# A change to a kernel

A Trainium2 kernel in raw Bass. Each change is traced through the code before it is run; then its result is given, and at the end why.

## The inputs

The reference program's inputs, by name, type and shape:

~~~text
x: float32 [1250, 512]
src: int32 [41250]
dst: int32 [41250]
edge_attr_512: float32 [41250, 512]
L0_gnn_virt_h: float32 [1, 512]
L0_gnn_virt_edge_index: int32 [2, 1]
L0_gnn_Wq: float32 [512, 512]
L0_gnn_Wk: float32 [512, 512]
L0_gnn_Wv: float32 [512, 512]
L0_gnn_bn_gamma: float32 [512]
L0_gnn_bn_beta: float32 [512]
L0_mix_w_qkv: float32 [512, 1536]
L0_mix_w_out: float32 [512, 512]
L0_mix_b_out: float32 [512]
L0_ffn_gate_w: float32 [8, 512]
L0_ffn_w1: float32 [8, 512, 128]
L0_ffn_b1: float32 [8, 128]
L0_ffn_w2: float32 [8, 128, 512]
L0_ffn_b2: float32 [8, 512]
L0_ffn_sw1: float32 [512, 512]
L0_ffn_sb1: float32 [512]
L0_ffn_sw2: float32 [512, 512]
L0_ffn_sb2: float32 [512]
L1_gnn_Wm: float32 [512, 512]
L1_gnn_bm: float32 [512]
L1_gnn_Wu: float32 [512, 1024]
L1_gnn_bu: float32 [512]
L1_gnn_gamma: float32 [512]
L1_gnn_beta: float32 [512]
L1_mix_qkv_w: float32 [1536, 512]
L1_mix_qkv_b: float32 [1536]
L1_mix_out_w: float32 [512, 512]
L1_mix_out_b: float32 [512]
L1_mix_ln_gamma: float32 [512]
L1_mix_ln_beta: float32 [512]
L1_ffn_attn_w: float32 [512, 1]
L1_ffn_attn_b: float32 [1]
L1_ffn_gate_w: float32 [512, 8]
L1_ffn_gate_b: float32 [8]
L1_ffn_w1: float32 [8, 512, 256]
L1_ffn_b1: float32 [8, 256]
L1_ffn_w2: float32 [8, 256, 512]
L1_ffn_b2: float32 [8, 512]
~~~

## The kernel

This version passes the check below. Parts that the changes do not touch are left out, as marked.

~~~python
import concourse.bass as bass
from concourse import mybir
from contextlib import ExitStack
import numpy as np
F32 = mybir.dt.float32
F32R = mybir.dt.float32r
BF16 = mybir.dt.bfloat16
FP16 = mybir.dt.float16
I32 = mybir.dt.int32
U32 = mybir.dt.uint32
U16 = mybir.dt.uint16
ALU = mybir.AluOpType
ACT = mybir.ActivationFunctionType
AX = mybir.AxisListType
ds = bass.ds
N = 1250
D = 512
E = 41250
H = 8
DH = D // H
P = 125
NT = N // P
NP = NT // 2
KT = D // 128
# ... lines 25 to 29 left out
CH = G * GC
# ... lines 31 to 33 left out
class Kernel:
    def __init__(self, nc, ctx):
        self.nc, self.ctx = nc, ctx
        self.banks = ctx.enter_context(nc.psum_tensor("banks", [128, 8, 512], F32))
        self.sems = []
    def sem(self, name):
        self.sems.append(self.nc.alloc_semaphore(name=name))
        return self.sems[-1]
# ... lines 42 to 45 left out
    def keep(self, name, shape, dt):
        return self.ctx.enter_context(self.nc.sbuf_tensor(name, shape, dt))
def edge_phase(k, src, dst, edge_attr, counts, esum_d, deg, ident, ident_in, x_in, x, stats):
    nc = k.nc
    ctx = ExitStack()
    with ctx:
        def sb(name, shape, dt):
            return ctx.enter_context(nc.sbuf_tensor(name, shape, dt))
# ... lines 54 to 99 left out
        s_tre = k.sem("s_tre")
        banks = k.banks
        block = ctx.enter_context(nc.Block())
# ... lines 103 to 204 left out
        def _(pe):
# ... lines 206 to 238 left out
            for t in range(NT):
                r0, r1 = pairs_of_visits(pe, t)
                if t >= 2:
                    pe.wait_ge(s_tre, t - 1)
# ... lines 243 to 252 left out
        def _(act):
            act.dma_start(ident[:, :], ident_in).then_inc(s_const, 16)
            act.dma_start(x[:, 0, :], x_in[0:P, :]).then_inc(s_x[0], 16)
            for t in range(NT):
                s = t % 2
                act.wait_ge(s_fin, t + 1)
                act.sem_inc(s_use[NS - 1], UP)
                if t >= 2:
                    act.wait_ge(s_ste[s], t // 2 * 16)
                act.copy(es[:, s, :], banks[:P, 4 * s + 3, :]).then_inc(s_es, 1)
                act.copy(deg[:, t:t + 1], banks[:P, 4 * s + 2, N - 2 * SW:N - 2 * SW + 1])
                act.copy(ct[:, :].rearrange("p (b f) -> p b f", b=3), banks[:P, 4 * s:4 * s + 3, 0:SW]).then_inc(s_ct, 1)
                if t + 1 < NT:
                    act.dma_start(x[:, t + 1, :], x_in[(t + 1) * P:(t + 2) * P, :]).then_inc(s_x[1 - s], 16)
                act.wait_ge(s_es, t + 1)
                act.dma_start(esum_d[t], es[:, s, :]).then_inc(s_ste[s], 16)
                act.wait_ge(s_tr, t + 1)
                act.copy(counts[:, t, 0:8, :].rearrange("p (b a) f -> p b (a f)", b=2),
                         banks[:P, 4 * s:4 * s + 2, 0:4 * P])
                act.copy(counts[:, t, 8:NT, :].rearrange("p a f -> p (a f)"),
                         banks[:P, 4 * s + 2, 0:2 * P]).then_inc(s_tre, 1)
            stats.root(act)
class Weights:
    def __init__(self, k, sb, name, pieces, stages=2):
        self.pieces, self.stages = [], stages
        for dram, hi, lo in pieces:
            rows = min(max(1, STAGE // hi.shape[-1]), hi.shape[1])
            self.pieces += [((dram, r, rows), hi[:, r:r + rows], lo[:, r:r + rows])
                            for r in range(0, hi.shape[1], rows)] if len(hi.shape) == 3 else [((dram, 0, 0), hi, lo)]
        self.stage = sb(f"{name}_stage", [128, stages, STAGE], F32)
        self.s_in = [k.sem(f"s_{name}_w_in{b}") for b in range(stages)]
        self.s_hi = k.sem(f"s_{name}_w_hi")
        self.s_lo = k.sem(f"s_{name}_w_lo")
    def view(self, n):
        hi = self.pieces[n][1]
        rows, size = hi.shape[0], hi.free_size()
        flat = self.stage[:rows, n % self.stages, 0:size]
        return flat if len(hi.shape) == 2 else flat.rearrange("p (a b) -> p a b", b=hi.shape[-1])
    def load(self, sp, *chosen, first=0, last=None):
        for n, ((dram, r, rows), _, _) in list(enumerate(self.pieces))[first:last]:
            if n >= self.stages:
                sp.wait_ge(self.s_lo, n - self.stages + 1)
            if callable(dram):
                dram = dram(*chosen)
            if rows:
                dram = dram[:, r:r + rows]
            sp.dma_start(self.view(n), dram).then_inc(self.s_in[n % self.stages], 16)
    def high(self, act):
        for n, (_, hi, _) in enumerate(self.pieces):
            act.wait_ge(self.s_in[n % self.stages], 16 * (n // self.stages + 1))
            act.copy(hi, self.view(n)).then_inc(self.s_hi, 1)
    def low(self, dve):
        for n, (_, hi, lo) in enumerate(self.pieces):
            dve.wait_ge(self.s_hi, n + 1)
            dve.tensor_tensor(lo, self.view(n), hi.bitcast(F32), ALU.subtract).then_inc(self.s_lo, 1)
    def split(self, pool):
        for n, (_, hi, lo) in enumerate(self.pieces):
            pool.wait_ge(self.s_in[n % self.stages], 16 * (n // self.stages + 1))
            pool.tensor_copy(hi, self.view(n)).then_inc(self.s_hi, 1)
            pool.wait_ge(self.s_hi, n + 1)
            pool.tensor_tensor(lo, self.view(n), hi.bitcast(F32), ALU.subtract).then_inc(self.s_lo, 1)
    def wait(self, pe, pieces=None):
        pe.wait_ge(self.s_lo, pieces or len(self.pieces))
def product(pe, out, lhs, rhs, at, terms, first=True, last=True):
    n = 0
    for term in terms:
        for a, b in ((0, 0), (0, 1), (1, 0)):
            l, r = at(lhs[a], rhs[b], term)
            n += 1
            ins = pe.matmul(out, l, r, start=first and n == 1, stop=last and n == 3 * len(terms))
    return ins
class Normed:
    def __init__(self, k, sb, name, x, mean, rstd, ident, bank, affine=None):
        self.k, self.x, self.mean, self.rstd, self.ident, self.bank = k, x, mean, rstd, ident, bank
# ... lines 327 to 335 left out
    def parts(self):
        return self.hi, self.lo
# ... lines 338 to 352 left out
    def transposes(self, pe, i):
        for h in range(2):
            pe.wait_ge(self.s_xn, 2 * i + h + 1)
            for c in range(KT):
                ins = pe.transpose(self.k.banks[:, self.bank + h, c * P:(c + 1) * P],
                                   self.xn[:, h, c * 128:(c + 1) * 128], self.ident[:P, :P])
            ins.then_inc(self.s_xt, 1)
    def psum(self, h):
        return self.k.banks[:, self.bank + h, 0:KT * P].rearrange("p (c n) -> p c n", n=P)
    def high(self, act, i, used=None, value=0, step=0, halves=(0, 1)):
        for h in halves:
            act.wait_ge(self.s_xt, 2 * i + h + 1)
            if used is not None:
                act.wait_ge(used, value + step * h)
            act.copy(self.hi[:, :, h, :], self.psum(h)).then_inc(self.s_hi, 1)
    def low(self, dve, i):
        for h in range(2):
            dve.wait_ge(self.s_xt, 2 * i + h + 1)
            dve.wait_ge(self.s_hi, 2 * i + h + 1)
            dve.tensor_tensor(self.lo[:, :, h, :], self.psum(h), self.hi[:, :, h, :].bitcast(F32),
                              ALU.subtract).then_inc(self.s_lo, 1)
    def wait(self, pe, i):
        pe.wait_ge(self.s_lo, 2 * i + 2)
def half_of(h):
    return lambda xt, w, c: (xt[:, c, h, :], w[:, c, :])
def feature_tile(f):
    return lambda w, xt, c: (w[:, c, f * 128:(f + 1) * 128], xt[:, c, :, :].rearrange("p h n -> p (h n)"))
def chain(eng, sem, start=0):
# ... lines 381 to 386 left out
class Stats:
    def __init__(self, k, sb, name, x, mean, rstd, again=None):
        self.x, self.mean, self.rstd, self.again = x, mean, rstd, again
# ... lines 390 to 396 left out
    def tile(self, dve, t, landed=None):
        if landed is not None:
            dve.wait_ge(landed, t * 16 + 16)
        dve.bn_stats(flat(self.stats, t), flat(self.x, t)).then_inc(self.s_bn, 1)
# ... lines 401 to 403 left out
    def finish(self, dve):
        mean, rstd, again, mv, var = self.mean, self.rstd, self.again, self.mv, self.var
# ... lines 406 to 414 left out
        if again is not None:
            link(dve.tensor_tensor(var[:, 0, :], rstd[:, :], rstd[:, :], ALU.mult))
# ... lines 417 to 419 left out
            link(dve.reciprocal(again[:, :], var[:, 1, :]))
            link(dve.tensor_tensor(again[:, :], again[:, :], rstd[:, :], ALU.mult))
    def root(self, act):
        act.wait_ge(self.s_st, 2)
        act.activation(self.var[:, 1, :], self.var[:, 0, :], ACT.Sqrt).then_inc(self.s_sq, 1)
        if self.again is not None:
            act.wait_ge(self.s_st, 6)
            act.activation(self.var[:, 1, :], self.var[:, 0, :], ACT.Sqrt).then_inc(self.s_sq, 1)
# ... lines 428 to 480 stand in the diff
                        ins = product(pe, banks[:P, 4 + h, :], xt.parts(), wv, half_of(h), range(KT))
                        ins.then_inc(s_vp, 1)
# ... lines 483 to 704 stand in the diff
    with ExitStack() as ctx:
        def sb(nm, shape, dt):
            return ctx.enter_context(nc.sbuf_tensor(f"{name}_{nm}", shape, dt))
        def sem(nm):
            return k.sem(f"s_{name}_{nm}")
        kvw = [sb(f"kvw{a}", [128, KT, D], F32R) for a in range(2)]
        ks8 = [sb(f"ks8{a}", [128, KT, H], F32R) for a in range(2)]
        sel = sb("sel", [H, KT, 128], F32R)
        wq = [sb(f"wq{a}", [128, KT, D], F32R) for a in range(2)]
        bq = sb("bq", [128, KT], F32)
        rows = sb("rows", [P, 5, D], F32)
        s_row = sem("row")
        gb = (rows[:, 3, :], rows[:, 4, :]) if affine else None
        bias = qkv_b is not None
        var = sb("var", [P, D], F32) if norm else None
        with ExitStack() as inner:
            def sbi(nm, shape, dt):
                return inner.enter_context(nc.sbuf_tensor(nm, shape, dt))
            wk = [sbi(f"{name}_wk{a}", [128, KT, D], F32R) for a in range(2)]
            wv = [sbi(f"{name}_wv{a}", [128, KT, D], F32R) for a in range(2)]
# ... lines 725 to 728 left out
            late = Weights(k, sbi, f"{name}l", [
# ... lines 730 to 734 left out
            kh, kl, vh, vl = (sbi(f"{name}_{nm}", [P, 2, D], F32R) for nm in ("kh", "kl", "vh", "vl"))
            vf = sbi(f"{name}_vf", [P, 2, D], F32) if bias else None
            kb = sbi(f"{name}_kb", [P, 2, D], F32) if bias else None
            ones = sbi(f"{name}_ones", [P, 2], F32)
# ... lines 739 to 745 left out
            s_kp, s_vp = sem("kp"), sem("vp")
            s_kb, s_vb = sem("kb"), sem("vb")
            s_ke, s_kf = sem("ke"), sem("kf")
            s_kh, s_kl, s_vh, s_vl = sem("kh"), sem("kl"), sem("vh"), sem("vl")
            s_kv = sem("kv")
            s_one, s_f, s_w, s_wh = sem("one"), sem("f"), sem("w"), sem("wh")
# ... lines 752 to 785 left out
            def _(pool):
                pool.memset(ones[:, :], 1.0).then_inc(s_one, 1)
                late.split(pool)
                if norm:
                    pool.sem_inc(s_ba, 1)
                    pool.memset(sums_sq[:, :], 0.0).then_inc(s_ba, 1)
                    with pool.Fori(0, NP) as i:
                        for h in range(2):
                            pool.wait_ge(s_ba, 2 * i + h + 2)
                            pool.wait_ge(s_bs, 2 * i + h + 1)
                            pool.tensor_tensor(sums_sq[:, :], sums_sq[:, :], sq[:, h, :], ALU.add).then_inc(s_ba, 1)
            @block.tensor
            def _(pe):
# ... lines 799 to 821 left out
                def sums(i):
                    for h in range(2):
                        pe.wait_ge(s_kl, 2 * i + h + 1)
                        pe.wait_ge(s_vl, 2 * i + h + 3)
                        for j in range(KT):
                            c = slice(128 * j, 128 * (j + 1))
                            for a, b in ((vh, kh), (vh, kl), (vl, kh)):
                                pe.matmul(banks[:, 6, c], a[:, h, c], b[:, h, c], start=False, stop=False,
                                          skip_group_check=True)
# ... lines 831 to 955 left out
        xt = Normed(k, sb, f"{name}q", x, mean, rstd, ident, 0, gb)
# ... lines 957 to 959 left out
        s_qp, s_qe, s_qf, s_qh, s_ql = sem("qp"), sem("qe"), sem("qf"), sem("qh"), sem("ql")
        s_z = sem("z")
# ... lines 962 to 965 left out
        s_o, s_t, s_y, s_b, s_ab = sem("o"), sem("t"), sem("y"), sem("b"), sem("ab")
        block = ctx.enter_context(nc.Block())
# ... lines 968 to 1110 left out
def flat(a, t):
    return a[:, ds(t, 1), :].rearrange("p a f -> p (a f)")
def plain(a, b, c):
    return a[:, c, :], b[:, c, :]
def experts_phase(k, x, mean, rstd, ident, sel, gate_w, w1, sw1, w2, sw2, b1_cols, b2_rows):
    nc, banks = k.nc, k.banks
    EX, FT = 8, 12
    with ExitStack() as ctx:
        def sb(nm, shape, dt):
            return ctx.enter_context(nc.sbuf_tensor(f"moe_{nm}", shape, dt))
        def sem(nm):
            return k.sem(f"s_moe_{nm}")
# ... lines 1123 to 1134 left out
        late = Weights(k, sb, "moel", [
            (w2.rearrange("e p f -> p e f"), v2[0][:, 0:EX], v2[1][:, 0:EX]),
            (sw2.rearrange("(c p) f -> p c f", p=128), v2[0][:, EX:], v2[1][:, EX:])])
        xt = Normed(k, sb, "moex", x, mean, rstd, ident, 0)
# ... lines 1139 to 1155 left out
        s_r = sem("r")
        s_p = sem("p")
# ... lines 1158 to 1160 left out
        s_y = sem("y")
        block = ctx.enter_context(nc.Block())
# ... lines 1163 to 1165 left out
        def _(sp):
            sp.dma_start(b1[:, :], b1_cols).then_inc(s_bl, 16)
            sp.dma_start(hp[0:EX, :, :].rearrange("p a b -> p (a b)"), sel[:, 0:4 * P]).then_inc(s_bl, 16)
            sp.dma_start(hr[0:EX, :, :].rearrange("p a b -> p (a b)"), sel[:, 4 * P:8 * P]).then_inc(s_bl, 16)
            sp.dma_start(g1[0:EX, 0:2, :, :].rearrange("p a b c -> p (a b c)")[:, 0:EX * 128 - 8 * P],
                         sel[:, 8 * P:EX * 128]).then_inc(s_bl, 16)
            w.load(sp)
            late.load(sp)
        @block.gpsimd
        def _(pool):
            pool.iota(iota8[:, :], [[1, EX]], base=0, channel_multiplier=0,
                      allow_small_or_imprecise_dtypes=True).then_inc(s_c0, 1)
            late.split(pool)
# ... lines 1179 to 1221 left out
        def _(act):
# ... lines 1223 to 1226 left out
            with act.Fori(0, NP) as i:
                act.wait_ge(s_gs, LINKS * i + 2)
                act.activation(g1[:, 1], g1[:, 0], ACT.Exp).then_inc(s_ge, 1)
                for q in range(FT + 1):
                    if q < FT:
# ... lines 1232 to 1234 left out
                        act.activation(hr[:, q % 2, :], banks[:, 2 + q % 3, 0:2 * P], ACT.Relu,
                                       bias=b1[:, f:f + 1]).then_inc(s_r, 1)
# ... lines 1237 to 1320 left out
def graph_phase(k, x, y, mean, rstd, ident, deg, counts_d, esum_d, wm, wu, bias_rows, gamma, beta):
    nc, banks = k.nc, k.banks
    with ExitStack() as ctx:
        def sb(nm, shape, dt):
            return ctx.enter_context(nc.sbuf_tensor(f"gn_{nm}", shape, dt))
        def sem(nm):
            return k.sem(f"s_gn_{nm}")
# ... lines 1328 to 1332 left out
        late = Weights(k, sb, "gnl", [(wu.rearrange("(c p) f -> p c f", p=128), wus[0][:], wus[1][:])], stages=1)
# ... lines 1334 to 1336 left out
        cin = sb("cin", [P, NT, P], U16)
# ... lines 1338 to 1341 left out
        at = [sb(f"at{a}", [128, KT, 2, P], F32R) for a in range(2)]
        gt = sb("gt", [2, 2, P], F32R)
        mt = [sb(f"mt{a}", [128, KT, 2, P], F32R) for a in range(2)]
        xt = Normed(k, sb, "gnx", x, mean, rstd, ident, 0)
# ... lines 1346 to 1352 left out
        s_in = [sem(f"in{a}") for a in range(2)]
# ... lines 1354 to 1357 left out
        s_at = sem("at")
# ... lines 1359 to 1365 left out
        s_ln, s_sq, s_f1, s_f2 = sem("ln"), sem("sq"), sem("f1"), sem("f2")
        block = ctx.enter_context(nc.Block())
        def tile_of(eng, n):
            return n % NT if isinstance(n, int) else eng.snap(nc.s_assert_within(n % NT, 0, NT - 1))
        @block.sync
        def _(sp):
            def load(n):
                t = tile_of(sp, n)
                sp.wait_ge(s_cl, n + 1)
                sp.dma_start(cin[:, :, :], counts_d[ds(t, 1), :, :, :].rearrange("t p a d -> (t p) a d")).then_inc(s_in[0], 16)
                sp.wait_ge(s_e1, n + 1)
                sp.dma_start(ein[:, :], esum_d[ds(t, 1), :, :].rearrange("t p f -> (t p) f")).then_inc(s_in[1], 16)
            load(0)
            w.load(sp)
            late.load(sp, last=2)
            load(1)
            late.load(sp, first=2, last=4)
            load(2)
            late.load(sp, first=4)
            late.wait(sp)
            sp.dma_start(row[:, 0, :], gamma.partition_broadcast(P)).then_inc(s_row, 16)
            sp.dma_start(row[:, 1, :], beta.partition_broadcast(P)).then_inc(s_row, 16)
            with sp.Fori(0, NP) as i:
                load(2 * i + 3)
# ... lines 1390 to 1393 left out
        def _(pool):
            late.split(pool)
            pool.wait_ge(s_row, 32)
            with pool.Fori(0, NT) as t:
                pool.tensor_tensor(flat(y, t), flat(y, t), row[:, 1, :], ALU.add).then_inc(s_yb, 1)
        @block.tensor
        def _(pe):
# ... lines 1401 to 1408 left out
            pe.sem_inc(s_ag, 1)
            pe.sem_inc(s_at, 2)
            pe.sem_inc(s_mp, 1)
# ... lines 1412 to 1577 left out
def pooled_phase(k, x, mean, rstd, ident, attn_w, attn_b, gate_w, gate_b, w1, b1_cols, w2, b2, out):
    nc, banks = k.nc, k.banks
    EX, HT, TOP = 8, 2, 2
    with ExitStack() as ctx:
        def sb(nm, shape, dt):
            return ctx.enter_context(nc.sbuf_tensor(f"po_{nm}", shape, dt))
        def sem(nm):
            return k.sem(f"s_po_{nm}")
        chosen = sb("chosen", [1, TOP], I32)
        gcol = sb("gcol", [P, TOP], F32)
        ones = sb("ones", [P, 128], F32)
        with ExitStack() as inner:
            def sbi(nm, shape, dt):
                return inner.enter_context(nc.sbuf_tensor(f"po_{nm}", shape, dt))
# ... lines 1592 to 1614 left out
            def _(sp):
                sp.dma_start(aw[:, :], attn_w.partition_broadcast(P)).then_inc(s_in, 16)
                sp.dma_start(ab[:, :], attn_b.partition_broadcast(P)).then_inc(s_in, 16)
                sp.dma_start(gw[:, :, :], gate_w.rearrange("(c p) e -> p c e", p=128)).then_inc(s_in, 16)
                sp.dma_start(gb[:, :], gate_b.partition_broadcast(1)).then_inc(s_in, 16)
# ... lines 1620 to 1690 left out
            def _(act):
                stats.root(act)
                act.wait_ge(s_s, 5)
                act.activation(sc[:, 1, :], sc[:, 0, :], ACT.Exp, bias=top[:P, 1:2]).then_inc(s_e, 1)
                act.wait_ge(s_s, 10)
                act.activation(r1[:, 2], r1[:, 1], ACT.Exp).then_inc(s_ge, 1)
# ... lines 1697 to 1719 left out
        pieces = []
# ... lines 1721 to 1728 left out
        xt = Normed(k, sb, "pox", x, mean, rstd, ident, 0)
# ... lines 1730 to 1732 left out
        s_b1, s_one = sem("b1"), sem("one")
# ... lines 1734 to 1739 left out
        s_y = sem("y")
        block = ctx.enter_context(nc.Block())
        @block.sync
        def _(sp):
            e = [sp.value_load(chosen[0:1, j:j + 1], min_val=0, max_val=EX - 1) for j in range(TOP)]
            for j in range(TOP):
                sp.dma_start(b1[:, j * HT:(j + 1) * HT], b1_cols[ds(e[j], 1)].rearrange("a p f -> (a p) f"))\
                  .then_inc(s_b1, 16)
            w.load(sp, e)
            with sp.Fori(0, NT) as t:
                sp.wait_ge(s_y, TOP * t + TOP + 2)
                sp.dma_start(out[ds(t * P, P), :], flat(x, t)).then_inc(s_out, 16)
            sp.wait_ge(s_out, NT * 16)
# ... lines 1753 to 1775 left out
        def _(act):
# ... lines 1777 to 1780 left out
            with act.Fori(0, NP) as i:
                for f in range(FT):
                    act.wait_ge(s_h, FT * i + f + 1)
                    act.wait_ge(s_hl, FT * i + f + 1)
                    act.activation(hf[:, f % 2, :], banks[:, 2 + f % 2, 0:2 * P], ACT.Gelu,
                                   bias=b1[:, f:f + 1]).then_inc(s_f, 1)
                    act.wait_ge(s_f, FT * i + f + 1)
                    act.copy(ht[0][:, f, :, :].rearrange("p h n -> p (h n)"), hf[:, f % 2, :]).then_inc(s_hh, 1)
                xt.high(act, i + 1, s_h, FT * i + FT)
                for n in range(2 * TOP):
                    act.wait_ge(s_o, 2 * TOP * i + n + 1)
                    act.wait_ge(s_y, 2 * TOP * i + n + 1)
                    act.activation(eo[:, n % 2, :], banks[:P, 4 + n % 2, :], ACT.Gelu).then_inc(s_g, 1)
        @block.vector
        def _(dve):
            dve.sem_inc(s_hl, 2)
            dve.sem_inc(s_y, 2)
            dve.memset(one_r[:, :].bitcast(F32), 1.0).then_inc(s_one, 1)
# ... lines 1799 to 1801 left out
            with dve.Fori(0, NP) as i:
                xt.rows(dve, i + 1)
                for f in range(FT):
                    dve.wait_ge(s_hh, FT * i + f + 1)
                    dve.tensor_tensor(ht[1][:, f, :, :].rearrange("p h n -> p (h n)"), hf[:, f % 2, :],
                                      ht[0][:, f, :, :].bitcast(F32).rearrange("p h n -> p (h n)"),
                                      ALU.subtract).then_inc(s_hl, 1)
                xt.low(dve, i + 1)
                for n in range(2 * TOP):
                    h, j = divmod(n, TOP)
                    t = 2 * i + h
                    dve.wait_ge(s_g, 2 * TOP * i + n + 3)
                    if j:
                        dve.wait_ge(s_y, 2 * TOP * i + n + 2)
                    dve.scalar_tensor_tensor(flat(x, t), eo[:, n % 2, :], gcol[:, j:j + 1], flat(x, t), ALU.mult,
                                             ALU.add).then_inc(s_y, 1)
def graph_transformer(nc, x_in, src, dst, edge_attr, ident_in, mask_in, head_cols, head_rows, sel_in, mean_in,
                      wq, wk, wv, bn_gamma, bn_beta, mix0_wqkv, mix0_wout, mix0_bout,
                      f0_gate, f0_w1, f0_sw1, f0_w2, f0_sw2, f0_b1, f0_b2,
                      gn_wm, gn_wu, gn_bias, gn_gamma, gn_beta,
                      mix1_wqkv, mix1_b, mix1_bq, mix1_wout, mix1_bout, mix1_gamma, mix1_beta,
                      f1_attn_w, f1_attn_b, f1_gate_w, f1_gate_b, f1_w1, f1_b1, f1_w2, f1_b2, out):
    counts_d = nc.dram_tensor("edge_counts", [NT, P, NT, P], U16).ap()
    esum_d = nc.dram_tensor("edge_sums", [NT, P, D], F32).ap()
    with ExitStack() as ctx:
        k = Kernel(nc, ctx)
        ident = k.keep("ident", [128, 128], F32)
        mean = k.keep("mean", [P, NT], F32)
        rstd = k.keep("rstd", [P, NT], F32)
        again = k.keep("again", [P, NT], F32)
# ... lines 1832 to 1845 stand in the diff
            x, y = y, x
            experts_phase(k, x, mean, rstd, ident, sel_in, f0_gate, f0_w1, f0_sw1, f0_w2, f0_sw2, f0_b1, f0_b2)
            k.clear()
            mix_phase(k, "mix1", x, y, mean, again, ident, mask_in, head_cols, head_rows, mix1_wqkv, mix1_b, mix1_bq, mix1_wout, mix1_bout,
                      affine=(mix1_gamma, mix1_beta), base=(mean, rstd))
            graph_phase(k, x, y, mean, rstd, ident, deg, counts_d, esum_d, gn_wm, gn_wu, gn_bias, gn_gamma, gn_beta)
            pooled_phase(k, y, mean, rstd, ident, f1_attn_w, f1_attn_b, f1_gate_w, f1_gate_b, f1_w1, f1_b1, f1_w2, f1_b2, out)
# ... lines 1853 to 1902 left out
~~~

## The check

Each version is built for the chip and then run in the instruction-level simulator with its race detector on. The run must end, and the outputs must be finite and agree with the reference within bounds. A version can fail by a data race, a semaphore race, a deadlock, NaN or inf, wrong values, a read of memory that it has not written, or a refusal by the build. The simulator fills memory that was never written with NaN and refuses most reads of bytes that still belong to an earlier tile.

## Change 1, to the kernel above

~~~diff
--- before.py
+++ after.py
@@ -428,53 +428,53 @@
 def attention_phase(k, x, y, mean, rstd, counts, counts_d, ident, Wq, Wk, Wv):
     nc = k.nc
     banks = k.banks
+    HP = H // 2
+    QW = HP * 2 * P
     with ExitStack() as ctx:
         def sb(name, shape, dt):
             return ctx.enter_context(nc.sbuf_tensor(name, shape, dt))
-        kst = sb("kst", [128, H, N], F32R)
-        vs = sb("vs", [P, NT, H, DH + 1], F32)
-        wq = [sb(f"wq_s{a}", [128, KT, D], F32R) for a in range(2)]
+        kh = sb("kh", [128, HP, N], F32R)
+        kl = sb("kl", [128, HP, N], F32R)
+        vs = sb("vs", [P, NT, D], F32)
+        qraw = y[:, :, :].rearrange("p (i t) f -> p i (t f)", t=2)
         with ExitStack() as inner:
             def sbi(name, shape, dt):
                 return inner.enter_context(nc.sbuf_tensor(name, shape, dt))
             wk = [sbi(f"wk_s{a}", [128, KT, D], F32R) for a in range(2)]
+            wq = [sbi(f"wq_s{a}", [128, KT, D], F32R) for a in range(2)]
             wv = [sbi(f"wv_s{a}", [128, KT, D], F32R) for a in range(2)]
             w = Weights(k, sbi, "akv", [(src.rearrange("(c p) f -> p c f", p=128), t[0][:], t[1][:])
-                                        for src, t in ((Wk, wk), (Wv, wv))], stages=3)
-            late = Weights(k, sbi, "aq", [(Wq.rearrange("(c p) f -> p c f", p=128), wq[0][:], wq[1][:])])
+                                        for src, t in ((Wk, wk), (Wq, wq), (Wv, wv))], stages=3)
             xt = Normed(k, sbi, "akv", x, mean, rstd, ident, 0)
             s_stc = k.sem("s_akv_stc")
-            s_one = k.sem("s_akv_one")
-            s_kp = k.sem("s_akv_kp")
+            s_fp = k.sem("s_akv_fp")
             s_kh = k.sem("s_akv_kh")
             s_kl = k.sem("s_akv_kl")
+            s_qc = k.sem("s_akv_qc")
             s_vp = k.sem("s_akv_vp")
             s_vc = k.sem("s_akv_vc")
             block = inner.enter_context(nc.Block())
-            rows = ((0, 64), (64, 128))
-            def kcols(i):
-                return ds(i * 2 * P, 2 * P)
+            def fbank(a):
+                return banks[:, (2, 3, 6, 7)[a], 0:2 * P]
             @block.sync
             def _(sp):
                 w.load(sp)
-                late.load(sp)
                 sp.dma_start(counts_d.rearrange("t p a d -> p t a d"), counts[:, :, :, :]).then_inc(s_stc, 16)
                 sp.wait_ge(s_stc, 16)
-            @block.gpsimd
-            def _(pool):
-                pool.memset(vs[:, :, :, DH:DH + 1], 1.0).then_inc(s_one, 1)
-                late.split(pool)
             @block.tensor
             def _(pe):
                 xt.transposes(pe, 0)
-                w.wait(pe, len(w.pieces) // 2)
                 with pe.Fori(0, NP) as i:
                     xt.wait(pe, i)
+                    w.wait(pe, 2)
+                    for a in range(HP):
+                        pe.wait_ge(s_qc, HP * i + a + 1)
+                        product(pe, fbank(a), wk, xt.parts(), feature_tile(a), range(KT)).then_inc(s_fp, 1)
                     xt.transposes(pe, i + 1)
-                    for a in range(4):
-                        pe.wait_ge(s_kl, 4 * i + a + 1)
-                        product(pe, banks[:, 2 + a % 2, 0:2 * P], wk, xt.parts(), feature_tile(a),
-                                range(KT)).then_inc(s_kp, 1)
+                    w.wait(pe, 4)
+                    for a in range(HP):
+                        pe.wait_ge(s_kl, HP * i + a + 1)
+                        product(pe, fbank(a), wq, xt.parts(), feature_tile(a), range(KT)).then_inc(s_fp, 1)
                     w.wait(pe)
                     for h in range(2):
                         pe.wait_ge(s_vc, 2 * i + h + 1)
@@ -483,222 +483,203 @@
             @block.scalar
             def _(act):
                 act.sem_inc(s_vc, 2)
+                act.sem_inc(s_qc, HP)
                 xt.high(act, 0)
                 w.high(act)
-                act.wait_ge(s_one, 1)
                 with act.Fori(0, NP) as i:
-                    for a in range(4):
-                        act.wait_ge(s_kp, 4 * i + a + 1)
-                        for e, (r0, r1) in enumerate(rows):
-                            ins = act.copy(kst[r0:r1, 2 * a + e, kcols(i)], banks[r0:r1, 2 + a % 2, 0:2 * P])
-                        ins.then_inc(s_kh, 1)
+                    for a in range(HP):
+                        act.wait_ge(s_fp, 2 * HP * i + a + 1)
+                        act.copy(kh[:, a, ds(i * 2 * P, 2 * P)], fbank(a)).then_inc(s_kh, 1)
+                    for a in range(HP):
+                        act.wait_ge(s_fp, 2 * HP * i + HP + a + 1)
+                        act.copy(qraw[:, ds(i, 1), a * 2 * P:(a + 1) * 2 * P].rearrange("p i n -> p (i n)"),
+                                 fbank(a)).then_inc(s_qc, 1)
                     for h in range(2):
                         act.wait_ge(s_vp, 2 * i + h + 1)
-                        act.copy(vs[:, ds(2 * i + h, 1), :, 0:DH].rearrange("p a h d -> p (a h) d"),
-                                 banks[:P, 4 + h, :].rearrange("p (h d) -> p h d", d=DH)).then_inc(s_vc, 1)
+                        act.copy(flat(vs, 2 * i + h), banks[:P, 4 + h, :]).then_inc(s_vc, 1)
                         xt.high(act, i + 1, s_vp, 2 * i + 1, 1, (h,))
             @block.vector
             def _(dve):
-                dve.sem_inc(s_kl, 2)
                 xt.rows(dve, 0)
                 xt.low(dve, 0)
                 w.low(dve)
                 with dve.Fori(0, NP) as i:
                     xt.rows(dve, i + 1)
-                    for a in range(4):
-                        dve.wait_ge(s_kh, 4 * i + a + 1)
-                        for e, (r0, r1) in enumerate(rows):
-                            q0, q1 = rows[1 - e]
-                            ins = dve.tensor_tensor(kst[q0:q1, 2 * a + e, kcols(i)], banks[r0:r1, 2 + a % 2, 0:2 * P],
-                                                    kst[r0:r1, 2 * a + e, kcols(i)].bitcast(F32), ALU.subtract)
-                        ins.then_inc(s_kl, 1)
+                    for a in range(HP):
+                        cols = ds(i * 2 * P, 2 * P)
+                        dve.wait_ge(s_kh, HP * i + a + 1)
+                        dve.tensor_tensor(kl[:, a, cols], fbank(a), kh[:, a, cols].bitcast(F32),
+                                          ALU.subtract).then_inc(s_kl, 1)
                     xt.low(dve, i + 1)
         UNITS = NT // 2
-        SR, ER, PR, AHEAD = 4, 4, 4, 4
-        NU = H * UNITS
-        QU = 2 * UNITS
-        HG = H // 2
-        qh = sb("qh", [128, H, 2 * P], F32R)
-        ql = sb("ql", [128, H, 2 * P], F32R)
-        er = sb("er", [P, ER, 2, 2 * P], F32)
-        pr = sb("pr", [P, PR, 2, 2 * P], F32)
-        so = sb("so", [DH + 1, 2, 2 * P], F32)
-        zr = sb("zr", [P, 2, 2, HG], F32)
-        on = sb("on", [P, 2, D // 2], F32)
-        xt = Normed(k, sb, "att", x, mean, rstd, ident, 0)
-        s_qp = k.sem("s_qp")
+        NU = HP * UNITS
+        TOTAL = NP * NU
+        AHEAD, RING = 3, 5
+        HI = float(np.exp(np.float32(5.0)))
+        qh = sb("qh", [128, 2, QW], F32R)
+        ql = sb("ql", [128, 2, QW], F32R)
+        er = sb("er", [P, RING, 2, 4 * P], F32)
+        so = sb("so", [128, 2, 4 * P], F32)
+        zr = sb("zr", [P, 2, 2, 4], F32)
+        ones = sb("ones", [P, 32], F32)
+        zsel = sb("zsel", [128, 2], F32)
+        five = sb("five", [P, 2], F32)
+        s_c = k.sem("s_c")
         s_qh = k.sem("s_qh")
         s_ql = k.sem("s_ql")
         s_s = k.sem("s_s")
+        s_r = k.sem("s_r")
         s_e = k.sem("s_e")
-        s_c = k.sem("s_c")
         s_p = k.sem("s_p")
         s_av = k.sem("s_av")
         s_so = k.sem("s_so")
         s_ot = k.sem("s_ot")
+        s_z = k.sem("s_z")
+        s_y = k.sem("s_y")
         s_on = k.sem("s_on")
-        s_n = k.sem("s_n")
-        s_y = k.sem("s_y")
         block = ctx.enter_context(nc.Block())
-        rows = ((0, 64), (64, 128))
-        LO, HI = float(np.exp(np.float32(-5.0))), float(np.exp(np.float32(5.0)))
+        def place(n):
+            i, m = divmod(n, NU)
+            p, u = divmod(m, UNITS)
+            return i, p, u
+        @block.gpsimd
+        def _(pool):
+            pool.memset(five[:, 0:1], 5.0)
+            pool.memset(five[:, 1:2], -5.0)
+            pool.memset(ones[:, :], 1.0)
+            pool.memset(zsel[:, :], 0.0).then_inc(s_c, 1)
+            pool.wait_ge(s_c, 1)
+            for g in range(4):
+                pool.memset(zsel[32 * g:32 * g + 1, g // 2:g // 2 + 1], 1.0).then_inc(s_c, 1)
         @block.tensor
         def _(pe):
-            def q_product(i, a):
-                pe.wait_ge(s_ql, 4 * i + a + 1)
-                product(pe, banks[:, 2, 0:2 * P], wq, xt.parts(), feature_tile(a), range(KT)).then_inc(s_qp, 1)
-            def scores(i, n):
-                h, u = divmod(n, UNITS)
-                if n % QU == 0:
-                    pe.wait_ge(s_ql, 4 * i + n // QU + 2)
-                pe.wait_ge(s_e, NU * i + n + 1)
+            def scores(n):
+                i, p, u = place(n)
+                if n % NU == 0:
+                    pe.wait_ge(s_ql, i + 1)
+                if n >= 2:
+                    pe.wait_ge(s_r, n - 1)
+                cols_q = slice(p * 2 * P, (p + 1) * 2 * P)
                 for j in range(2):
                     cols = slice((2 * u + j) * P, (2 * u + j + 1) * P)
-                    out = banks[:P, 4 + n % SR, j * 2 * P:(j + 1) * 2 * P]
-                    pe.matmul(out, kst[:, h, cols], qh[:, h, :], start=True, stop=False)
-                    ins = pe.matmul(out, kst[:, h, cols], ql[:, h, :], start=False, stop=True)
+                    for m, (a, b) in enumerate(((kh, qh), (kh, ql), (kl, qh))):
+                        for e in range(2):
+                            r = slice(64 * e, 64 * e + 64)
+                            ins = pe.matmul(banks[:P, 4 + n % 2 * 2 + e, j * 2 * P:(j + 1) * 2 * P], a[r, p, cols],
+                                            b[r, i % 2, cols_q], start=m == 0, stop=m == 2)
                 ins.then_inc(s_s, 1)
-            def back(i, h):
-                if h == 0:
-                    xt.wait(pe, i + 1)
-                if h == HG:
-                    pe.wait_ge(s_on, 2 * i + 2)
-                pe.wait_ge(s_so, H * i + h + 3)
+            def values(n):
+                i, p, u = place(n)
+                if u == 0 and HP * i + p >= 2:
+                    pe.wait_ge(s_on, HP * i + p - 1)
+                pe.wait_ge(s_p, 2 * n + 2)
+                out = banks[:, 2 + p % 2, :]
+                for j in range(2):
+                    for g in range(4):
+                        e, col = g // 2, DH * 2 * p + 32 * g
+                        pe.matmul(out[32 * g:32 * g + 32, 0:2 * P], vs[:, 2 * u + j, col:col + 32],
+                                  er[:, n % RING, e, j * 2 * P:(j + 1) * 2 * P], start=u == 0 and j == 0,
+                                  stop=u == UNITS - 1 and j == 1)
+                for g in range(4):
+                    e, j = divmod(g, 2)
+                    ins = pe.matmul(out[32 * g:32 * g + 32, 2 * P:4 * P], ones[:, :],
+                                    er[:, n % RING, e, j * 2 * P:(j + 1) * 2 * P], start=u == 0, stop=u == UNITS - 1)
+                ins.then_inc(s_av, 1)
+            def back(n):
+                i, p, _ = place(n)
+                q = HP * i + p
+                pe.wait_ge(s_so, q + 1)
+                if q:
+                    pe.wait_ge(s_on, q)
                 for g in range(2):
-                    ins = pe.transpose(banks[:P, g, h % HG * (DH + 1):(h % HG + 1) * (DH + 1)],
-                                       so[:, h % 2, g * P:(g + 1) * P], ident[:DH + 1, :DH + 1])
+                    pe.transpose(banks[:P, g, 128 * p:128 * p + 128], so[:, p % 2, g * P:(g + 1) * P], ident[:, :])
+                for g in range(2):
+                    ins = pe.matmul(banks[:P, 2 + p % 2, 4 * P + 2 * g:4 * P + 2 * g + 2],
+                                    so[:, p % 2, (2 + g) * P:(3 + g) * P], zsel[:, :], start=True, stop=True)
                 ins.then_inc(s_ot, 1)
-            pe.sem_inc(s_av, PR)
-            xt.transposes(pe, 0)
-            xt.wait(pe, 0)
-            for a in range(4):
-                q_product(0, a)
+            pe.wait_ge(s_c, 5)
             for n in range(AHEAD):
-                scores(0, n)
-            with pe.Fori(0, NP) as i:
-                for n in range(NU):
-                    h, u = divmod(n, UNITS)
-                    if n + AHEAD < NU:
-                        scores(i, n + AHEAD)
-                    else:
-                        scores(i + 1, n + AHEAD - NU)
-                    if n == 3:
-                        pe.wait_ge(s_on, 2 * i + 1)
-                        xt.transposes(pe, i + 1)
-                    pe.wait_ge(s_p, NU * i + n + 1 + ER)
-                    if u == 0:
-                        pe.wait_ge(s_so, H * i + h + 1)
-                        if h % 2 == 0:
-                            pe.wait_ge(s_ql, 4 * i + h // 2 + 5)
-                    for j in range(2):
-                        ins = pe.matmul(banks[:DH + 1, 2 + h % 2, 0:2 * P], vs[:, 2 * u + j, h, :], pr[:, n % PR, j, :],
-                                        start=u == 0 and j == 0, stop=u == UNITS - 1 and j == 1)
-                    ins.then_inc(s_av, 1)
-                    if n % QU == 7:
-                        if n < QU:
-                            xt.wait(pe, i + 1)
-                        pe.wait_ge(s_so, H * i + h + 2)
-                        q_product(i + 1, n // QU)
-                    if h and u == 2:
-                        back(i, h - 1)
-                back(i, H - 1)
+                scores(n)
+            for n in range(TOTAL):
+                if n + AHEAD < TOTAL:
+                    scores(n + AHEAD)
+                values(n)
+                if n >= 7 and n % UNITS == 2:
+                    back(n - 3)
+            back(TOTAL - 1)
         @block.scalar
         def _(act):
-            def q_high(i, a):
-                act.wait_ge(s_qp, 4 * i + a + 1)
-                for e, (r0, r1) in enumerate(rows):
-                    for q0, q1 in rows:
-                        ins = act.copy(qh[q0:q1, 2 * a + e, :], banks[r0:r1, 2, 0:2 * P])
-                ins.then_inc(s_qh, 1)
-            def out(i, h):
-                act.wait_ge(s_av, NU * i + UNITS * (h + 1) + PR)
-                if h >= 2:
-                    act.wait_ge(s_ot, H * i + h - 1)
-                act.copy(so[:, h % 2, :], banks[:DH + 1, 2 + h % 2, 0:2 * P]).then_inc(s_so, 1)
-            act.sem_inc(s_e, SR)
-            act.sem_inc(s_so, 2)
-            xt.high(act, 0)
-            for a in range(4):
-                q_high(0, a)
-            with act.Fori(0, NP) as i:
-                for n in range(NU):
-                    h, u = divmod(n, UNITS)
-                    act.wait_ge(s_s, NU * i + n + 1)
-                    act.wait_ge(s_p, NU * i + n + 1)
-                    act.activation(er[:, n % ER, :, :].rearrange("p j n -> p (j n)"),
-                                   banks[:P, 4 + n % SR, 0:4 * P], ACT.Exp, scale=1.0 / 8.0).then_inc(s_e, 1)
-                    if n == 5:
-                        xt.high(act, i + 1, s_qp, 4 * i + 4)
-                    if n % QU == 9:
-                        q_high(i + 1, n // QU)
-                    if h and u == 1:
-                        out(i, h - 1)
-                out(i, H - 1)
+            def queries(i):
+                act.copy(qh[:, i % 2, :], qraw[:, i, 0:QW]).then_inc(s_qh, 1)
+            def rect(n):
+                act.wait_ge(s_s, n + 1)
+                if n >= RING:
+                    act.wait_ge(s_av, n - RING + 1)
+                act.activation(er[:, n % RING, :, :], banks[:P, 4 + n % 2 * 2:6 + n % 2 * 2, 0:4 * P], ACT.Relu,
+                               bias=five[:, 0:1], scale=1.0 / 8.0).then_inc(s_r, 1)
+            queries(0)
+            act.wait_ge(s_c, 5)
+            rect(0)
+            for n in range(TOTAL):
+                if n % NU == 8 and n // NU + 1 < NP:
+                    queries(n // NU + 1)
+                if n + 1 < TOTAL:
+                    rect(n + 1)
+                act.wait_ge(s_r, n + 1)
+                act.activation(er[:, n % RING, :, :], er[:, n % RING, :, :], ACT.Exp,
+                               bias=five[:, 1:2]).then_inc(s_e, 1)
         @block.vector
         def _(dve):
-            def q_low(i, a):
-                dve.wait_ge(s_qh, 4 * i + a + 1)
-                for e, (r0, r1) in enumerate(rows):
-                    for q0, q1 in rows:
-                        ins = dve.tensor_tensor(ql[q0:q1, 2 * a + e, :], banks[r0:r1, 2, 0:2 * P],
-                                                qh[r0:r1, 2 * a + e, :].bitcast(F32), ALU.subtract)
-                ins.then_inc(s_ql, 1)
-            def clip(i, n):
-                dve.wait_ge(s_e, NU * i + n + 1 + SR)
-                dve.tensor_scalar(er[:, n % ER, :, :], er[:, n % ER, :, :], HI, LO, ALU.min, ALU.max).then_inc(s_c, 1)
-            def divide(i, q):
-                dve.wait_ge(s_ot, H * i + HG * (q + 1))
-                out = banks[:P, 0:2, 0:HG * (DH + 1)].rearrange("p g (h d) -> p g h d", d=DH + 1)
-                first = 6 * (2 * i + q)
-                dve.tensor_scalar(zr[:, 0], out[:, :, :, DH:DH + 1].rearrange("p g h d -> p g (h d)"), 1e-6, None,
-                                  ALU.add).then_inc(s_n, 1)
-                dve.wait_ge(s_n, first + 1)
-                dve.reciprocal(zr[:, 1], zr[:, 0]).then_inc(s_n, 1)
-                dve.wait_ge(s_n, first + 2)
-                for g in range(2):
-                    ins = dve.tensor_tensor(on[:, g, :].rearrange("p (h d) -> p h d", d=DH), out[:, g, :, 0:DH],
-                                            zr[:, 1, g, :].unsqueeze(2).to_broadcast([P, HG, DH]), ALU.mult)
-                    ins.then_inc(s_n, 1)
-                dve.wait_ge(s_n, first + 4)
-                dve.sem_inc(s_on, 1)
+            def queries_low(i):
+                dve.wait_ge(s_qh, i + 1)
+                dve.tensor_tensor(ql[:, i % 2, :], qraw[:, i, 0:QW], qh[:, i % 2, :].bitcast(F32),
+                                  ALU.subtract).then_inc(s_ql, 1)
+            def weigh(n):
+                i, p, u = place(n)
+                dve.wait_ge(s_e, n + 1)
+                for e in range(2):
+                    a = er[:, n % RING, e, :].rearrange("p (j g d) -> p j g d", j=2, g=2)
+                    cnt = counts[:, 2 * i:2 * i + 2, 2 * u:2 * u + 2, :].rearrange("p g j d -> p j g d")
+                    dve.scalar_tensor_tensor(a, a, HI, cnt, ALU.min, ALU.mult).then_inc(s_p, 1)
+            def out(n):
+                i, p, _ = place(n)
+                dve.wait_ge(s_av, n + 1)
+                dve.tensor_copy(so[:, p % 2, :], banks[:, 2 + p % 2, 0:4 * P]).then_inc(s_so, 1)
+            def divide(n):
+                i, p, _ = place(n)
+                q = HP * i + p
+                dve.wait_ge(s_ot, q + 1)
+                if q >= 2:
+                    dve.wait_ge(s_on, q - 1)
+                dve.tensor_scalar(zr[:, p % 2, 0, :], banks[:P, 2 + p % 2, 4 * P:4 * P + 4], 1e-6, None,
+                                  ALU.add).then_inc(s_z, 1)
+                dve.wait_ge(s_z, 2 * q + 1)
+                dve.reciprocal(zr[:, p % 2, 1, :], zr[:, p % 2, 0, :]).then_inc(s_z, 1)
+                dve.wait_ge(s_z, 2 * q + 2)
                 dve.wait_ge(s_y, 2 * i + 2)
                 for g in range(2):
-                    ys = y[:, ds(2 * i + g, 1), q * (D // 2):(q + 1) * (D // 2)].rearrange("p a f -> p (a f)")
-                    dve.tensor_tensor(ys, ys, on[:, g, :], ALU.add).then_inc(s_n, 1)
-            dve.sem_inc(s_ql, 1)
-            dve.sem_inc(s_on, 1)
-            dve.sem_inc(s_p, ER)
-            xt.rows(dve, 0)
-            xt.low(dve, 0)
-            for a in range(4):
-                q_low(0, a)
-            with dve.Fori(0, NP) as i:
-                clip(i, 0)
-                for n in range(NU):
-                    h, u = divmod(n, UNITS)
-                    if n + 1 < NU:
-                        clip(i, n + 1)
-                    dve.wait_ge(s_c, NU * i + n + 1)
-                    dve.wait_ge(s_av, NU * i + n + 1)
-                    cnt = counts[:, ds(2 * i, 2), 2 * u:2 * u + 2, :].rearrange("p g j d -> p j g d")
-                    dve.tensor_tensor(pr[:, n % PR, :, :].rearrange("p j (g d) -> p j g d", g=2),
-                                      er[:, n % ER, :, :].rearrange("p j (g d) -> p j g d", g=2), cnt,
-                                      ALU.mult).then_inc(s_p, 1)
-                    if n == 0:
-                        xt.rows(dve, i + 1)
-                    if n in (1, 2):
-                        t = ds(2 * i + n - 1, 1)
-                        dve.tensor_scalar(y[:, t, :].rearrange("p a f -> p (a f)"),
-                                          x[:, t, :].rearrange("p a f -> p (a f)"), mean[:, t], rstd[:, t],
-                                          ALU.subtract, ALU.mult).then_inc(s_y, 1)
-                    if n == 5:
-                        xt.low(dve, i + 1)
-                    if n % QU == 9:
-                        q_low(i + 1, n // QU)
-                    if n == UNITS * HG + 2:
-                        divide(i, 0)
-                divide(i, 1)
-                dve.wait_ge(s_n, 6 * (2 * i + 2))
+                    for e in range(2):
+                        ys = y[:P, 2 * i + g, DH * (2 * p + e):DH * (2 * p + e + 1)]
+                        ins = dve.scalar_tensor_tensor(ys, banks[:P, g, 128 * p + DH * e:128 * p + DH * (e + 1)],
+                                                       zr[:, p % 2, 1, 2 * g + e:2 * g + e + 1], ys, ALU.mult, ALU.add)
+                ins.then_inc(s_on, 1)
+            def own_rows(t):
+                dve.tensor_scalar(y[:P, t, :], x[:, t, :], mean[:, t:t + 1], rstd[:, t:t + 1], ALU.subtract,
+                                  ALU.mult).then_inc(s_y, 1)
+            queries_low(0)
+            for n in range(TOTAL):
+                i, m = divmod(n, NU)
+                weigh(n)
+                if m in (2, 4):
+                    own_rows(2 * i + m // 2 - 1)
+                if m == 9 and i + 1 < NP:
+                    queries_low(i + 1)
+                if n >= 6 and n % UNITS == 1:
+                    out(n - 2)
+                if n >= 9 and n % UNITS == 4:
+                    divide(n - 5)
+            out(TOTAL - 1)
+            divide(TOTAL - 1)
 def mix_phase(k, name, x, y, mean, rstd, ident, mask_in, head_cols, head_rows, wqkv, qkv_b, q_cols, wout, out_b, affine=None, base=None,
               norm=None):
     nc, banks = k.nc, k.banks
@@ -1832,14 +1813,15 @@
         deg = k.keep("deg", [P, NT], F32)
         with ExitStack() as rows:
             x = rows.enter_context(nc.sbuf_tensor("rows_x", [P, NT, D], F32))
-            y = rows.enter_context(nc.sbuf_tensor("rows_y", [P, NT, D], F32))
+            yq = rows.enter_context(nc.sbuf_tensor("rows_y", [128, NT, D], F32))
+            y = yq[:P, :, :]
             with ExitStack() as inner:
                 def sb(name, shape, dt):
                     return inner.enter_context(nc.sbuf_tensor(name, shape, dt))
                 counts = sb("counts", [P, NT, NT, P], U16)
                 stats = Stats(k, sb, "st0", x, mean, rstd)
                 edge_phase(k, src, dst, edge_attr, counts, esum_d, deg, ident, ident_in, x_in, x, stats)
-                attention_phase(k, x, y, mean, rstd, counts, counts_d, ident, wq, wk, wv)
+                attention_phase(k, x, yq, mean, rstd, counts, counts_d, ident, wq, wk, wv)
             k.clear()
             mix_phase(k, "mix0", x, y, mean, rstd, ident, mask_in, head_cols, head_rows, mix0_wqkv, None, None, mix0_wout, mix0_bout,
                       norm=(mean_in, bn_gamma, bn_beta))
~~~

### Trace

1. Hunks in order.
 - Projection setup: `kst` becomes `kh`/`kl` [128, 4, 1250], `vs` becomes [125, 10, 512], `wq` moves inside, `qraw` views `y`. The gpsimd block and `late` go.
 - Projection loop: banks 2, 3, 6, 7 through `fbank`; semaphores `s_fp`, `s_kh`, `s_kl`, `s_qc`.
 - Attention: unrolled over TOTAL = 100 units. Rings are `er` (5 slots), `qh`/`ql`, `so` and `zr` (2 each); constants are `five`, `ones`, `zsel`. Scores use banks 4–7, values 2–3, transposes 0–1.
 - Caller: `rows_y` has 128 partitions, and `y` is its first 125.

2. Space. The old inner part was kst 40000, vs 20800, wq 16384, wk and wv 32768, plus stages and `late`'s stage. The new one is 40000 + 20480 + 49152 with one stage buffer fewer, so it shrinks. Later, qh/ql 16000, er 20000 and so 4000 replace more bytes than they add, since `pr`, `on`, `wq` and the second Normed are gone. `rows_y` keeps its bytes per partition. Space closes.

3. Weight waits. `w.wait(pe, 2)`, then 4, then all, fit two pieces per matrix if STAGE is 1024. The line defining STAGE is left out, so nothing is concluded from it. All six `high`/`low` pieces run on ACT and DVE before their loops. `load` waits only on `s_lo`, which DVE supplies.

4. Projection banks. Could K of trip i overwrite Q of trip i-1? K waits `s_qc >= 4i+a+1`. With the preset of 4, at i=1, a=0 that is 5, which is the first Q copy of trip 0. Q waits `s_kl >= 4i+a+1`, and `kl` follows `kh` through `s_kh`, so both readers of the bank are finished. ACT waits `s_fp` at 8i+a+1 and 8i+4+a+1, which matches eight increments per trip. At i=4 the last wait is 40 of 40.

5. Normed halves. `transposes(i+1)` now follows the K products, after `xt.wait(pe, i)`, so banks 0–1 have been read by then. `xt.high` waits `s_vp` 2i+1+h, which comes after all K and Q products in PE order and after V half h. `rows` is left out, but its call keeps its place at the top of the DVE loop. No cycle appears: kh needs K, kl needs kh, Q needs kl, V needs `s_vc`.

6. `qraw`. It is [128, 5, 1024], and each row has columns 0:1000 written on all 128 partitions. `queries` reads exactly 0:QW = 1000. Does `own_rows` destroy Q too early? It writes tiles 2i and 2i+1 at m = 2 and 4, after `queries_low(i)`, which waited `s_qh` and so follows ACT's read; DVE's own read is complete too, since `weigh(20i)` waits `s_e`, which comes behind PE's wait on `s_ql` in `scores(20i)`. Closed.

7. Constants. `zsel` is zeroed and waited on (`s_c` 1), then ones are set at partitions 0, 32, 64, 96, and readers wait for 5. `five` and `ones` precede these in the Pool queue. Each Pool core finishes its share of one instruction before it starts the next, and the readers wait on later completions, so those writes have landed.

8. Score ring. `scores(n)` waits `s_r >= n-1`, so rect n-2 has released banks 4+n%2*2 and the next. The two 64-row tiles go to different banks (`+ e`). In each bank j=0 finishes before j=1 starts. `rect(n)` at n >= 5 waits `s_av >= n-4`, the last reader of slot n%5. First trips: scores 0, 1, and 2 after rect 0; ACT does rect 0, rect 1, exp 0. At n=50, scores(53) needs rect(51), which needs values(46), already issued and not blocked. No cycle.

9. Output order. For q=0: `out(4)` at n=6, `back(4)` at PE n=7, `divide(4)` at n=9. `values(10)` waits `s_on >= 1`. Bank 2 is then free. `back` waits `s_on >= q`, so DVE has finished with banks 0–1. The end runs `out(99)`, `back(99)`, `divide(99)` with `s_z` at 40. Closed.

10. Layout of the sums. `e, j = divmod(g, 2)` puts denominators (e0,j0), (e0,j1), (e1,j0), (e1,j1) in quadrants 0–3. `zsel` column g//2 adds the two j, and `zr` index 2g+e agrees. Value rows 32g map to feature 64e+d, and the transpose returns them at 128p+64e+d. Closed.

11. Accumulation flags in bank 2+p%2. Values go to `out[32 * g:32 * g + 32, 0:2 * P]` with `start=u == 0 and j == 0`. Denominators go to columns 250:500 of the same bank and the same 32 partitions with `start=u == 0`. Does the second start disturb the first group, which stays open until u=4?
 Trip u=0, g=0: value j=0 starts and sets the bits of columns 0:250. Value j=1 adds. Then the `ones` matmul starts. The Trainium skill (PSUM page) states that a starting matmul clears the written bits over the whole 2 KiB bank for each 32-partition quadrant it writes, leaving data in place. The bits of columns 0:250 are now clear, and only 250:500 are set.

12. Trip u=1, j=0: the value matmul has start False and finds clear bits, so it overwrites. By the Trainium skill's PSUM page, a matmul without the start flag overwrites where the bit is clear and no error is raised. The u=0 partial sum, source tiles 0 and 1, is lost. j=1 and u=2..4 then add, because no later start touches this bank before u=4 ends. The denominators lose nothing: their own start comes last at u=0, and all five units are counted. The same holds in all four quadrants and for q = 0 to 19.

13. Does anything restore the loss? `out` copies 0:500 as it stands, `divide` scales by the full denominator, and no line adds the lost tiles back. Every destination with edges from nodes 0–249 loses those terms, about a fifth of the attention output. The numbers stay finite: the overwritten data was written, and denominators have 1e-6 added. A check on overlapping groups is possible, as `skip_group_check=True` elsewhere hints, but no printed line shows it refusing this form.

14. Weighing. Semaphore counts, slots and layouts close. The certain fault on every schedule is the second start in a shared bank and quadrant, which drops the first unit of each value sum. Forecast: the run ends with finite but wrong values; a refusal over the open group is the lesser possibility.

Verdict before the run: it gives wrong values (chance of passing: 14 in 100).

### Result

The version was refused by the build.

~~~text
AssertionError: scalar_tensor_tensor: in1 lowers to [[12500, 125], [125, 2], [1250, 2], [1, 125]], which has 3 free dimensions of more than one element; the compiler back end takes at most two besides the partition dimension (contiguous dimensions merge: slice or rearrange the operand so that they do, or issue one scalar_tensor_tensor per outer index) (the compiler back end: "ScalarTensorTensor instruction requires 2D or 3D inputs")
  line 1824, in graph_transformer: attention_phase(k, x, yq, mean, rstd, counts, counts_d, ident, wq, wk, wv)
  line 631, in attention_phase: @block.vector
  line 672, in _: weigh(n)
  line 643, in weigh: dve.scalar_tensor_tensor(a, a, HI, cnt, ALU.min, ALU.mult).then_inc(s_p, 1)
~~~

## Trying a fix

The message refuses `in1` of `scalar_tensor_tensor` in `weigh(n)`: `[[12500, 125], [125, 2], [1250, 2], [1, 125]]`. After the partition dimension come j (step 125), g (step 1250) and d (step 1); the rearrangement puts j outside g, so none merge. Two are allowed. The change's fused min-and-multiply brought this operand in. One instruction per j leaves `[1250, 2], [1, 125]`; both belong to one `e`, so the increment stays on the second and `2 * n + 2` still holds. Behind the refusal stands the fault of steps 11 and 12: the `ones` start clears the value sums' written bits. All eight banks are in use, so each bank and quadrant needs one group, opened by the first value matmul and closed by the last denominator.

~~~diff
--- before.py
+++ after.py
@@ -580,9 +580,9 @@
                         pe.matmul(out[32 * g:32 * g + 32, 0:2 * P], vs[:, 2 * u + j, col:col + 32],
                                   er[:, n % RING, e, j * 2 * P:(j + 1) * 2 * P], start=u == 0 and j == 0,
-                                  stop=u == UNITS - 1 and j == 1)
+                                  stop=False)
                 for g in range(4):
                     e, j = divmod(g, 2)
                     ins = pe.matmul(out[32 * g:32 * g + 32, 2 * P:4 * P], ones[:, :],
-                                    er[:, n % RING, e, j * 2 * P:(j + 1) * 2 * P], start=u == 0, stop=u == UNITS - 1)
+                                    er[:, n % RING, e, j * 2 * P:(j + 1) * 2 * P], start=False, stop=u == UNITS - 1)
                 ins.then_inc(s_av, 1)
             def back(n):
@@ -639,7 +639,9 @@
                 dve.wait_ge(s_e, n + 1)
                 for e in range(2):
-                    a = er[:, n % RING, e, :].rearrange("p (j g d) -> p j g d", j=2, g=2)
-                    cnt = counts[:, 2 * i:2 * i + 2, 2 * u:2 * u + 2, :].rearrange("p g j d -> p j g d")
-                    dve.scalar_tensor_tensor(a, a, HI, cnt, ALU.min, ALU.mult).then_inc(s_p, 1)
+                    for j in range(2):
+                        a = er[:, n % RING, e, j * 2 * P:(j + 1) * 2 * P].rearrange("p (g d) -> p g d", g=2)
+                        cnt = counts[:, 2 * i:2 * i + 2, 2 * u + j, :]
+                        ins = dve.scalar_tensor_tensor(a, a, HI, cnt, ALU.min, ALU.mult)
+                    ins.then_inc(s_p, 1)
             def out(n):
                 i, p, _ = place(n)
~~~

Each `cnt` now has two free dimensions, and `s_p` still gains two per unit. The first value start clears the whole bank in its quadrant, so the first `ones` matmul overwrites columns 250:500 and later ones add; nothing clears the value bits before unit 4 ends. The main risk is a group check that follows exact columns rather than the bank: it could refuse a denominator without its own start. A pass is somewhat more likely than not. Chance of passing: 62 in 100.

The patched version passed the check.

The run confirms that the build takes the split instruction and that the check passes the single group per bank and quadrant. Only the split touches the refused operand. The flag mend ran in the same patch, so no run shows its effect alone, and the patched version was not run on a chip. The patch cures the refusal; it takes two instructions per `e` in place of one, so a unit takes four. "brought this operand in" holds for `scalar_tensor_tensor` only: the removed `tensor_tensor` read the same view, and the fusion moved it.

## Why change 1 failed

The deciding rule comes from the message and belongs to the instruction, not to the view: dimensions merge only where the outer step equals the inner step times its count, and `scalar_tensor_tensor` counts what is left. Before the change the clip was a `tensor_scalar` on `er` alone, and the counts were read by a `tensor_tensor`, which the build accepted with this view.

On a chip. The build refuses this version, so no program exists and nothing reaches a chip.

The trace in hindsight. No step visited the shapes of the operands in `weigh`. Step 1 names no count operand, and step 8 follows the ring `er`, but no step follows `s_p` or the shape of `dve.scalar_tensor_tensor(a, a, HI, cnt, ALU.min, ALU.mult)`. So the claim in step 14 that layouts close is false, and its forecast that the run ends with wrong values was wrong: no step checked that an operand legal for the removed `tensor_tensor` stays legal for the new instruction.

Step 13 kept a refusal in view, but for open accumulation groups, not this.

The "one stage buffer fewer" of step 2 holds only for whole stage tensors: `late`'s tensor goes, and it held two stages by the default `stages=2`, while `w` had three stages before and keeps three. Its conclusion that the space shrinks is not affected.

Steps 11 and 12 name a second fault, the denominators' `start=u == 0`. By the Trainium skill's PSUM page the reasoning stands, though no run showed the wrong values. The patched version does not have it: it writes `start=False`, and the values' start has already cleared those bits.

To carry over. For any `scalar_tensor_tensor`, one made by fusing two vector instructions included, write out each tensor input's steps and counts, merge what is contiguous, and count the free dimensions of more than one element that are left: this build takes at most two.
